# A change to a kernel

A Trainium2 kernel in raw Bass. Each change is traced through the code before it is run; then its result is given, and at the end why.

## The inputs

The reference program's inputs, by name, type and shape:

~~~text
x: float32 [1, 2048, 256]
ctx_2048: float32 [1, 1601, 512]
mask_S_fk1: float32 [2048]
mask_S_fk0: float32 [2048]
L0_xattn_Wq: float32 [256, 1024]
L0_xattn_Wk: float32 [512, 1024]
L0_xattn_Wv: float32 [512, 1024]
L0_xattn_Wo: float32 [1024, 256]
L0_xattn_bo: float32 [256]
L0_xattn_token_indices_A: int32 [2]
L0_xattn_token_indices_B: int32 [2]
L1_xattn_wq: float32 [256, 256]
L1_xattn_wk: float32 [512, 64]
L1_xattn_wv: float32 [512, 64]
L1_xattn_wo: float32 [256, 256]
L1_xattn_norm_w: float32 [256]
L2_xattn_Wq: float32 [256, 1024]
L2_xattn_Wk: float32 [512, 1024]
L2_xattn_Wv: float32 [512, 1024]
L2_xattn_Wo: float32 [1024, 256]
L2_xattn_bo: float32 [256]
L2_xattn_token_indices_A: int32 [2]
L2_xattn_token_indices_B: int32 [2]
L3_xattn_Wq: float32 [256, 1024]
L3_xattn_Wk: float32 [512, 1024]
L3_xattn_Wv: float32 [512, 1024]
L3_xattn_Wo: float32 [1024, 256]
L3_xattn_bo: float32 [256]
L3_xattn_token_indices_A: int32 [2]
L3_xattn_token_indices_B: int32 [2]
~~~

## The kernel

This version passes the check below. Parts that the changes do not touch are left out, as marked.

~~~python
from contextlib import ExitStack
import numpy as np
import concourse.bass as bass
from concourse import mybir
from concourse.alu_op_type import AluOpType as ALU
F32 = mybir.dt.float32
F32R = mybir.dt.float32r
I32 = mybir.dt.int32
ACT = mybir.ActivationFunctionType
AX = mybir.AxisListType
P128 = 128
BIG, HEADS, D = 3, 16, 64
GROUPS, D1 = 4, 16
ROUNDS = HEADS // GROUPS
NQ, NK, C, CC = 2048, 1601, 256, 512
PAIRS = HEADS // 2
QT, KT = NQ // P128, -(-NK // P128)
KREST = NK - (KT - 1) * P128
KP = NK + 1
KCH = [(0, 402), (402, 400), (802, 400), (1202, 400)]
JQ = NQ // 512
CT, CCT = C // P128, CC // P128
SUNITS = QT * len(KCH)
SUPPRESS, SCALE, EPS = 20.0, 0.125, 1e-5
NROWS = 5
NONE = 4096
SCALE1 = D1 ** -0.5
QD = 32
MROW = 3 * QD + D1
NP = 7
HU = KT * JQ
QITEMS = PAIRS * JQ
SROWS = D + 4
MXROW = SROWS
NSTG = 11
S_FROM, S_TO = 7, 23
ROW_ITEM = S_TO + 1
QUADS = BIG * PAIRS // 4
NW = BIG * PAIRS + 2
def rows_of(t):
    return KREST if t == KT - 1 else P128
def words(ap):
    return ap.bitcast(F32)
def part(n, j, parts=4):
    return range(n * j // parts, n * (j + 1) // parts)
PV = [range(t, min(t + 2, KT)) for t in range(0, KT, 2)]
STEPS = len(PV)
ROW_STEP = STEPS - 2
BEFORE_ROW = sum(len(PV[g + 1]) for g in range(ROW_STEP)) * JQ
def units(h, g):
    ahead = 0 if g + 1 < STEPS else 1
    return [(ahead, t, j) for t in PV[(g + 1) % STEPS] for j in range(JQ)] if h + ahead < HEADS else []
def s_tiles(h, g, u):
    if g >= ROW_STEP:
        v = u + (JQ * len(PV[ROW_STEP + 1]) if g > ROW_STEP else 0)
        return 2, (part(SUNITS, v, HU) if h + 2 < HEADS else range(0))
    v = JQ * sum(len(PV[i + 1]) for i in range(g)) + u
    if h + 1 >= HEADS:
        return 1, range(0)
    return 1, (part(SUNITS, v, BEFORE_ROW) if h == 0 else part(SUNITS, HU - BEFORE_ROW + v, HU))
def q_tiles(q):
    return part(SUNITS, q - S_FROM, S_TO - S_FROM) if S_FROM <= q < S_TO else range(0)
def o_item(h, g, u):
    if h % 2 == 1 and h >= 3 and g < 2 and u % 2 == 0:
        return 4 * g + u // 2
    return None
def takes_row(h, g, u):
    return g == ROW_STEP and u == 0 and h + 1 < HEADS
def takes_sums(h, g):
    return g == 1 and h > 0
def dve_tiles(h):
    return [1, 2] if h + 1 < HEADS else [1, 2] + list(range(5, KT - 2))
def pool_tiles(h):
    return list(range(3, KT if h + 1 < HEADS else 5))
def z_banks(H):
    return H + H // HEADS
def adds_before(tiles, H):
    return sum(2 * len(tiles(i % HEADS)) for i in range(H))
def group_o_item(h, g, u):
    return 4 * g + u // 2 if h % GROUPS == 1 and h > GROUPS and g < 2 and u % 2 == 0 else None
def group_q_item(h, g, u):
    return 2 * g + u // 4 if h % GROUPS == 2 and h + GROUPS < HEADS + 2 and g < 2 and u % 4 == 1 else None
# ... lines 83 to 104 left out
RING = ring_order()
RING_AT = {k: i for i, k in enumerate(RING)}
DVE_AT = {}
# ... lines 108 to 110 left out
def before_order():
    out = [("x", i, 0) for i in range(QT // 2)] + [("c", t, 0) for t in range(KT)]
    out += [("k", m, c) for m in range(2) for c in range(4)] + [("g", i, 0) for i in range(4)]
    for qd in range(QUADS):
        out += [("v", qd, t) for t in range(KT)]
        out += [("k", 2 + 4 * qd + i, c) for i in range(4) for c in range(4)]
    return out
# ... lines 118 to 133 left out
GRING = group_order()
GRING_AT = {k: i for i, k in enumerate(GRING)}
GDVE_AT = {}
# ... lines 137 to 139 left out
BEFORE = before_order()
BEFORE_AT = {k: i for i, k in enumerate(BEFORE)}
def attention_layers(nc, a):
    with ExitStack() as ctx:
        base = 16512
        def at(name, shape, offset, dt=F32):
            return nc.alloc_sbuf_tensor_at(name, shape, dt, offset=offset)
        def sem(name):
            return ctx.enter_context(nc.semaphore(name))
        def dram(name, shape):
            return nc.dram_tensor(name, shape, F32, kind="Internal").ap()
# ... lines 151 to 170 left out
        QS = [at(f"QS{b}", [128, NQ], o + 8192 * b, F32R) for b in range(3)]
        o += 3 * 8192
        QX = [at(f"QX{b}", [128, NQ], o + 8192 * b, F32R) for b in range(2)]
        o += 2 * 8192
        KS = [at(f"KS{b}", [128, KP], o + 6432 * b, F32R) for b in range(3)]
# ... lines 176 to 178 left out
        KX = [at(f"KX{b}", [128, KP], o + 6432 * b, F32R) for b in range(2)]
# ... lines 180 to 182 left out
        P = at("P", [128, NP, JQ, 512], o)
# ... lines 184 to 186 left out
        PG = [at(f"PG{i}", [128, 512], o + 2048 * i) for i in range(NP * JQ)]
# ... lines 188 to 198 left out
        On = at("On", [128, NQ], o)
        o += 8192
        Oraw = at("Oraw", [128, 2, 512], o)
        Zs = at("Zs", [128, 512], o + 4096)
        R4 = at("R4", [128, 512], o + 6144)
        Z2 = at("Z2", [128, 2, 512], o + 4096)
        R = at("R", [128, 2, 512], o + 8192)
# ... lines 206 to 240 left out
        KG = [KS[1], KX[0], KS[0], KX[1]]
        GQ = [QX[0], QX[1], QS[2]]
# ... lines 243 to 250 left out
        def bank(name):
            return ctx.enter_context(nc.psum_tensor(name, [128, 512], F32))
        ST = [bank(f"ST{i}") for i in range(3)]
        SS = [bank(f"SS{i}") for i in range(3)]
        OA, OB = bank("OA"), bank("OB")
        OAB = [OA, OB]
        PB = ST + SS + [OA, OB]
        GS = SS + [OB]
        GB = [ST[0], ST[1], OA, OB]
# ... lines 260 to 289 left out
        pe_out, dve_out, d_out = sem("pe_out"), sem("dve_out"), sem("d_out")
        gd_k, gd_wq, gd_wo = sem("gd_k"), sem("gd_wq"), sem("gd_wo")
        act_sq, pe_sq, dve_var = sem("act_sq"), sem("pe_sq"), sem("dve_var")
        dve_inv, act_rms, g_xq = sem("dve_inv"), sem("act_rms"), sem("g_xq")
        pool_ones, dve_sel = sem("pool_ones"), sem("dve_sel")
        gpe_q, gact_q, gpe_o = sem("gpe_q"), sem("gact_q"), sem("gpe_o")
        gd_q, gd_m = [sem(f"gd_q{b}") for b in range(3)], sem("gd_m")
        gpe_s, gdve_ss = sem("gpe_s"), sem("gdve_ss")
        gdve_m, gpe_m = sem("gdve_m"), sem("gpe_m")
        gpe_st, gact_p, gpe_pv = sem("gpe_st"), sem("gact_p"), sem("gpe_pv")
        gact_o, gpe_z = sem("gact_o"), sem("gpe_z")
        gact_z, gdve_r = sem("gact_z"), sem("gdve_r")
        gpool_on = sem("gpool_on")
        def wait(eng, s, value):
            if value > 0:
                eng.wait_ge(s, value)
        def wait_bank(eng, at):
            if at < len(PB):
                return
            kind, n, c = BEFORE[at - len(PB)]
            if kind == "x":
                eng.wait_ge(act_set, n + 1)
            elif kind == "c":
                eng.wait_ge(dve_cl, n + 1 if n < KT - 1 else KT + 1)
            elif kind == "g":
# ... lines 315 to 321 left out
        def wait_ring(eng, at):
            if at < len(SS):
                return
            kind, n, i = RING[at - len(SS)]
            if kind == "z":
                eng.wait_ge(act_z, z_banks(n) + i + 1)
            else:
                eng.wait_ge(dve_ss, DVE_AT[kind, n, i])
        def wait_group_ring(eng, at):
            if at < len(GS):
                return
            kind, n, i = GRING[at - len(GS)]
            if kind == "z":
                eng.wait_ge(gact_z, n + 1)
            else:
                eng.wait_ge(gdve_ss, GDVE_AT[kind, n, i])
        def wait_group_q(eng, rnd):
            for h in range(GROUPS * rnd, GROUPS * rnd + GROUPS):
                eng.wait_ge(gd_q[h % 3], 64 * (h // 3 + 1))
        def wait_added(eng, H, t):
            if t == 0:
                t = 1
            wait(eng, dve_a, added_by(dve_tiles, H, t))
            wait(eng, pool_a, added_by(pool_tiles, H, t))
        def added_by(tiles, H, t):
            mine = tiles(H % HEADS)
            return adds_before(tiles, H) + 2 * (mine.index(t) + 1) if t in mine else 0
        def k_stored(m):
            return 32 + 64 * (m // 2) if m % 2 == 0 else 64 * (m // 2)
        def slot(H, t):
            return (KT * (H % HEADS) + t) % NP
        def s_loaded(H):
            return sum(16 * (7 if i % HEADS == 0 else 4) for i in range(H % 3, H + 1, 3))
        def r_spread(H):
            return 128 * (H + 1 - (H + 1) // HEADS)
        def q_stored(l, q):
            return 16 * (l * len(range(q % NSTG, QITEMS, NSTG)) + q // NSTG + 1)
        block = ctx.enter_context(nc.Block())
        @block.sync
        def _(sp):
# ... lines 362 to 374 left out
            def load_wk(m):
                src = (a["gwk"], a["gwv"])[m] if m < 2 else a["wk"][m - 2, :, :, :]
                sp.dma_start(wk_raw[m % 2][:, :, :], src[:, :, :]).then_inc(d_wk[m % 2], 16)
            def load_wv(u):
                sp.dma_start(wv_raw[u % 2][:, :, :], a["wv"][u, :, :, :]).then_inc(d_wv[u % 2], 16)
            def load_wq(l, r):
                sp.dma_start(words((wqh, wql)[r][:, :, :, :]), dWq[l, r, :, :, :, :]).then_inc(d_wq, 16)
            def load_wq_raw(n):
                sp.dma_start(wq_raw[n % 2][:, :, :], a["wq"][n, :, :, :]).then_inc(d_wqr[n % 2], 16)
# ... lines 384 to 416 left out
            def next_wk(m):
                if m + 4 < NW:
                    sp.wait_ge(dve_wk, m + 3)
                    load_wk(m + 4)
# ... lines 421 to 454 left out
            def load_head_k(H):
                b, n = H % 3, H // 2
                sp.dma_start(words(KS[b][0:D, :]), dK[n, H % 2, 0, :, :]).then_inc(d_s[b], 16)
                sp.dma_start(words(KS[b][D:D + NROWS, :]), dExt[H // HEADS, :, :]).then_inc(d_s[b], 16)
            def load_head_b(H):
                sp.dma_start(words(QS[H % 3][D:SROWS, :]), dBias.rearrange("m r q -> (m r) q")).then_inc(d_s[H % 3], 16)
            def load_head_kx(H):
                sp.dma_start(words(KX[H % 2][:, :]), dK[H // 2, H % 2, :, :, :].rearrange("r d k -> (r d) k"))\
                    .then_inc(d_x[H % 2], 16)
            def wait_q(H):
                for q in range(JQ * (H // 2 % PAIRS), JQ * (H // 2 % PAIRS) + JQ):
                    sp.wait_ge(d_q[q % NSTG], q_stored(H // HEADS, q))
            def load_head_q(H):
                e = H % 2 * D
                sp.dma_start(words(QS[H % 3][0:D, :]), dQ[H // 2, 1, e:e + D, :]).then_inc(d_s[H % 3], 16)
            def load_head_qx(H):
                e = H % 2 * D
                for r in range(2):
                    sp.dma_start(words(QX[H % 2][r * D:r * D + D, :]), dQ[H // 2, r, e:e + D, :]).then_inc(d_x[H % 2], 16)
            def load_v(n):
                sp.dma_start(Vp[n % 2][:, :, :], dV[n, :, :, :]).then_inc(d_v[n % 2], 16)
            def load_wo(n):
                sp.dma_start(wo[n % 2][:, :], a["wo"][n, :, :]).then_inc(d_wo[n % 2], 16)
            def max_row(H):
                sp.wait_ge(dve_ss, DVE_AT["m", H, 0])
                sp.dma_start(words(QS[H % 3][MXROW:MXROW + 1, :]).rearrange("o (t p) -> o t p", p=128),
                             words(mrow[:, :])).then_inc(d_m, 16)
            def spread(H):
                sp.wait_ge(dve_r, z_banks(H) + 1)
                wait(sp, pool_on, 4 * H)
                for j in range(JQ):
                    for half in range(2):
                        r = 64 * (j % 2) + 32 * half
                        sp.dma_start(R[r:r + 32, j // 2, :], R4[32 * j:32 * j + 32, :]).then_inc(d_r, 16)
            def q_phase(l):
# ... lines 490 to 500 left out
                for q in range(QITEMS):
                    n = QITEMS * l + q
                    sp.wait_ge(pool_ql, n + 1)
                    sp.dma_start(dQ[n0 + q // JQ, :, :, q % JQ * 512:q % JQ * 512 + 512].rearrange("r d q -> d r q"),
                                 words(stq[q % NSTG][:, :, :])).then_inc(d_q[q % NSTG], 16)
                    if q == 10 and l == 0:
                        load_head_kx(0)
                    if q == 13:
                        wait_q(H0)
                        load_head_qx(H0)
                    if q == 16 and l == 0:
                        load_head_k(1)
                        load_head_b(1)
                    if q == 18:
                        load_head_q(H0 + 1)
                    if q == 22 and l == 0:
                        load_v(0)
                    if q == ROW_ITEM:
# ... lines 519 to 534 left out
            def head(l, h):
# ... lines 536 to 552 left out
                if h + 2 < HEADS:
                    wait_q(H + 2)
                    load_head_qx(H + 2)
                if h % 2 == 1 and H + 4 < end:
                    sp.wait_ge(pe_pv, KT * (H + 1))
                    load_v(H // 2 + 2)
                if h % 2 == 1 and h >= 3 and H + 2 < end:
                    sp.wait_ge(pe_o, 8 * (H // 2))
                    load_wo(H // 2 + 1)
            def stack(to, hi, lo, order, done):
                for i, r in enumerate(order):
                    rows = QD if i < 3 else D1
                    src = (hi, lo)[r]
                    sp.dma_start(words(to[i * QD:i * QD + rows, :]), src[0:rows, :]).then_inc(done, 16)
            def group_q(h):
                g = h % GROUPS
                if g == 0:
                    sp.wait_ge(gdve_ss, GDVE_AT["q", h // GROUPS, JQ - 1])
                q = slice(g * QD, g * QD + QD)
                stack(GQ[h % 3], words(Q4hi[q, :]), words(Q4lo[q, :]), (0, 1, 0, 1), gd_q[h % 3])
            def group_max(h):
                sp.wait_ge(gdve_ss, GDVE_AT["m", h, 0])
                sp.dma_start(words(GQ[h % 3][MROW:MROW + 1, :]).rearrange("o (t p) -> o t p", p=128),
                             words(mrow[:, :])).then_inc(gd_m, 16)
            def group_layer():
                sp.wait_ge(pe_st, HU * HEADS)
                sp.dma_start(gwq[:, :, :], a["gwq"][0, :, :, :]).then_inc(gd_wq, 16)
                sp.dma_start(gwo[:, :], a["gwo"][0, :, :]).then_inc(gd_wo, 16)
                sp.wait_ge(pool_ones, GROUPS)
                for g in range(GROUPS):
                    k = slice(g * QD, g * QD + QD)
                    stack(KG[g], dKG[0, k, :], dKG[1, k, :], (0, 0, 1, 1), gd_k)
                for h in range(3):
                    group_q(h)
                group_max(0)
                for h in range(HEADS):
                    if h + 1 < HEADS:
                        group_max(h + 1)
                    if h % GROUPS == 0 and h + GROUPS < HEADS:
                        sp.wait_ge(gpe_q, h + GROUPS)
                        sp.dma_start(gwq[:, :, :], a["gwq"][h // GROUPS + 1, :, :, :]).then_inc(gd_wq, 16)
                    if h % GROUPS == 1 and h > GROUPS:
                        sp.wait_ge(gpe_o, 8 * (h // GROUPS))
                        sp.dma_start(gwo[:, :], a["gwo"][h // GROUPS, :, :]).then_inc(gd_wo, 16)
                    if h == HEADS - 3:
                        sp.wait_ge(gpe_q, 4 * ROUNDS)
                        for r in range(2):
                            load_wq(1, r)
                        for n in range(PAIRS, PAIRS + 2):
                            load_v(n)
                            load_wo(n)
                    sp.wait_ge(gpe_st, (h + 1) * HU)
                    if h + 3 < HEADS:
                        group_q(h + 3)
                    if h == HEADS - 4:
                        load_head_k(HEADS)
                    if h == HEADS - 3:
                        load_head_kx(HEADS)
                    if h == HEADS - 2:
                        load_head_k(HEADS + 2)
                for b in range(3):
                    sp.wait_ge(gd_q[b], 64 * len(range(b, HEADS, 3)))
                for H in range(HEADS, HEADS + 3):
                    load_head_b(H)
                load_head_kx(HEADS + 1)
                sp.wait_ge(gpe_o, 8 * ROUNDS)
                load_head_k(HEADS + 1)
            for l in range(BIG):
                q_phase(l)
                for h in range(HEADS):
                    head(l, h)
                if l == 0:
                    group_layer()
            for t in range(0, QT, 4):
                sp.wait_ge(dve_out, t + 4)
                sp.dma_start(a["out"][t * 128:(t + 4) * 128, :].rearrange("(t p) c -> p t c", p=128),
                             x_out[:, t:t + 4, :]).then_inc(d_out, 16)
            sp.wait_ge(d_out, 16 * QT // 4)
        @block.gpsimd
        def _(gp):
# ... lines 633 to 642 left out
            gp.wait_ge(act_g, 4)
            gp.memset(Vg[:, :, :].rearrange("p t (g d) -> p (t g) d", g=GROUPS)[:, :, D1:QD], 1.0).then_inc(pool_vg, 1)
            def divide(H, j):
                c, r, e = j // 2, slice(64 * (j % 2), 64 * (j % 2) + 64), H % 2
                if H % HEADS == HEADS - 1:
                    gp.wait_ge(dve_r, z_banks(H) + c + 1)
                else:
                    gp.wait_ge(d_r, r_spread(H))
                gp.wait_ge(act_o, 2 * H + c + 1)
                wait(gp, pe_o, 8 * (H // 2))
                wait(gp, pool_on, 4 * H + j)
                gp.tensor_tensor(On[64 * e:64 * e + 64, j * 512:(j + 1) * 512], Oraw[r, c, :], R[r, c, :], ALU.mult)\
                    .then_inc(pool_on, 1)
            def head(H):
                first = adds_before(pool_tiles, H)
                for t in range(3, KT):
                    k = rows_of(t)
                    if H % HEADS > 0 and t in (7, 8, 9, 10):
                        gp.wait_ge(pool_a, first + 2 * min(t - 3, len(pool_tiles(H % HEADS))))
                        divide(H - 1, t - 7)
                        gp.wait_ge(pool_on, 4 * H - 3 + t - 7)
                    if t not in pool_tiles(H % HEADS):
                        continue
                    for c in range(2):
                        q = slice(2 * c, 2 * c + 2)
                        out = acc[H % 2][0:k, q, :]
                        gp.wait_ge(act_p, HU * H + JQ * t + 2 * c + 2)
                        if t == 3:
                            gp.wait_ge(dve_a, added_by(dve_tiles, H, 2) - 1 + c)
                        else:
                            gp.wait_ge(pool_a, first + 2 * (t - 4) + c + 1)
                        gp.tensor_tensor(out, out, P[0:k, slot(H, t), q, :], ALU.add).then_inc(pool_a, 1)
            def group_divide(h):
                g = h % GROUPS
                gp.wait_ge(gdve_r, h + 1)
                if g == 0 and h > 0:
                    gp.wait_ge(gpe_o, 8 * (h // GROUPS))
                for j in range(JQ):
                    q = slice(j * QD, j * QD + QD)
                    gp.tensor_tensor(On[g * QD:g * QD + QD, j * 512:(j + 1) * 512], Oraw[q, h % 2, :], R[q, h % 2, :],
                                     ALU.mult).then_inc(gpool_on, 1)
            def group_layer():
                gp.wait_ge(pe_st, HU * HEADS)
                gp.wait_ge(pool_on, 4 * HEADS)
                for k in KG:
                    gp.memset(words(k[3 * QD:4 * QD, :]), 1.0).then_inc(pool_ones, 1)
                for h in range(HEADS):
                    group_divide(h)
            for l in range(BIG):
                for n in range(QITEMS * l, QITEMS * (l + 1)):
                    i = n % QITEMS % NSTG
                    gp.wait_ge(act_qw, n + 1)
# ... lines 695 to 703 left out
        def _(pe):
# ... lines 705 to 723 left out
            def project_k(m):
                pe.wait_ge(dve_wk, m + 1)
                for c, (o, w) in enumerate(KCH):
                    at, b, k = BEFORE_AT["k", m, c], m % 2, slice(o, o + w)
                    wait_bank(pe, at)
                    bank = PB[at % 8][:, 0:w]
                    for ct in range(CCT):
                        pe.matmul(bank, wkh[b][:, ct, :], ch[:, ct, k], start=ct == 0, stop=False)
                        pe.matmul(bank, wkh[b][:, ct, :], cl[:, ct, k], start=False, stop=False)
                        last = pe.matmul(bank, wkl[b][:, ct, :], ch[:, ct, k], start=False, stop=ct == CCT - 1)
                    last.then_inc(pe_k, 1)
# ... lines 735 to 757 left out
            def s_tile(H, i):
                at = RING_AT["s", H, i]
                if i == 0:
                    pe.wait_ge(d_s[H % 3], s_loaded(H))
                wait_ring(pe, at)
                qt, (o, w) = i // len(KCH), KCH[i % len(KCH)]
                pe.matmul(SS[at % 3][:, 0:w], QS[H % 3][0:SROWS, qt * 128:(qt + 1) * 128], KS[H % 3][0:SROWS, o:o + w],
                          start=True, stop=True).then_inc(pe_s, 1)
            def transpose_max(H):
                at = RING_AT["m", H, 0]
                pe.wait_ge(dve_m, H + 1)
                wait_ring(pe, at)
                pe.transpose(SS[at % 3][0:QT, 0:128], negm[:, :], ident[:, :]).then_inc(pe_m, 1)
            def scores(H, t, j):
                n, k = HU * H + JQ * t + j, rows_of(t)
                if t == 0 and j == 0:
                    pe.wait_ge(d_x[H % 2], 48 * (H // 2 + 1))
                    pe.wait_ge(d_m, 16 * (H + 1))
                u = n % (HU * HEADS)
                if u < 3:
                    pe.wait_ge(act_qw, QITEMS * (H // HEADS) + max(i for i in range(QITEMS) if i % 3 == n % 3) + 1)
                wait(pe, act_p, n - 2)
                bank, q = ST[n % 3][0:k, :], slice(j * 512, (j + 1) * 512)
                pe.matmul(bank, KX[H % 2][:, t * 128:t * 128 + k], QX[H % 2][:, q], start=True, stop=False)
                pe.matmul(bank, KS[H % 3][0:MXROW + 1, t * 128:t * 128 + k], QS[H % 3][0:MXROW + 1, q],
                          start=False, stop=True).then_inc(pe_st, 1)
            def values(H, t):
                k, e, n = rows_of(t), H % 2, H // 2
                if t == 0:
                    pe.wait_ge(d_v[n % 2], 16 * (n // 2 + 1))
                    wait(pe, act_o, 2 * H)
                for j in range(JQ):
                    r = 64 * (j % 2)
                    last = pe.matmul(OAB[j // 2][r:r + 64, :], Vp[n % 2][0:k, t, 64 * e:64 * e + 64],
                                     P[0:k, slot(H, t), j, :], start=t == 0, stop=t == KT - 1)
                last.then_inc(pe_pv, 1)
            def sums(H):
                at = RING_AT["z", H, 0]
                wait_added(pe, H, KT - 1)
                wait_ring(pe, at)
                for j in range(JQ):
                    last = pe.matmul(SS[at % 3][32 * j:32 * j + 32, :], ones[:, 0:32], acc[H % 2][:, j, :],
                                     start=True, stop=True)
                last.then_inc(pe_z, 1)
# ... lines 802 to 815 left out
            def output(n, i):
                at, ct, j = RING_AT["o", n, i], i % CT, i // CT
                if i == 0:
                    pe.wait_ge(d_wo[n % 2], 16 * (n // 2 + 1))
                if ct == 0:
                    pe.wait_ge(pool_on, 4 * (2 * n + 1) + j + 1)
                wait_ring(pe, at)
                pe.matmul(SS[at % 3][:, :], wo[n % 2][:, ct * 128:(ct + 1) * 128], On[:, j * 512:(j + 1) * 512],
                          start=True, stop=True).then_inc(pe_o, 1)
            def q_phase(l):
                H0 = l * HEADS
                wait(pe, act_p, HU * H0)
                pe.wait_ge(d_wq, 32 * (l + 1))
                for q in range(QITEMS):
# ... lines 830 to 832 left out
                    if q >= 3:
                        pe.wait_ge(act_qw, n - 2)
                    if l == 0 and q < 4:
                        for b in (q,) if q < 3 else range(3, 8):
                            wait_bank(pe, 8 + max(i for i in range(len(BEFORE)) if i % 8 == b))
# ... lines 838 to 852 left out
            def head(l, h):
                H = l * HEADS + h
                for g in range(STEPS):
# ... lines 856 to 865 left out
                    for t in PV[g]:
                        values(H, t)
                    if h + 1 == HEADS and g + 1 == STEPS:
                        last_sums(H)
                    if takes_sums(h, g):
                        sums(H - 1)
            def end(l):
                for i in range(8):
                    output(l * PAIRS + PAIRS - 1, i)
            def group_project(rnd, j):
                at = GRING_AT["q", rnd, j]
                pe.wait_ge(gd_wq, 16 * (rnd + 1))
                if rnd == 0:
                    pe.wait_ge(g_xq, j + 1)
                wait_group_ring(pe, at)
                for ct in range(CT):
                    last = pe.matmul(GS[at % 4][:, :], gwq[:, ct, :], xq[:, ct, j * 512:(j + 1) * 512],
                                     start=ct == 0, stop=ct == CT - 1)
                last.then_inc(gpe_q, 1)
            def group_s(h, i):
                at = GRING_AT["s", h, i]
                if i == 0:
                    pe.wait_ge(gd_q[h % 3], 64 * (h // 3 + 1))
                wait_group_ring(pe, at)
                qt, (o, w) = i // len(KCH), KCH[i % len(KCH)]
                pe.matmul(GS[at % 4][:, 0:w], GQ[h % 3][0:MROW, qt * 128:(qt + 1) * 128],
                          KG[h % GROUPS][0:MROW, o:o + w], start=True, stop=True).then_inc(gpe_s, 1)
            def group_transpose_max(h):
                at = GRING_AT["m", h, 0]
                pe.wait_ge(gdve_m, h + 1)
                wait_group_ring(pe, at)
                pe.transpose(GS[at % 4][0:QT, 0:128], negm[:, :], ident[:, :]).then_inc(gpe_m, 1)
            def group_scores(h, t, j):
                n, k = HU * h + JQ * t + j, rows_of(t)
                if t == 0 and j == 0:
                    pe.wait_ge(gd_m, 16 * (h + 1))
                wait(pe, gact_p, n - 2)
                pe.matmul(ST[n % 3][0:k, :], KG[h % GROUPS][0:MROW + 1, t * 128:t * 128 + k],
                          GQ[h % 3][0:MROW + 1, j * 512:(j + 1) * 512], start=True, stop=True).then_inc(gpe_st, 1)
            def group_values(h, t):
                k, g = rows_of(t), h % GROUPS
                if t == 0:
                    wait(pe, gact_o, h)
                for j in range(JQ):
                    last = pe.matmul(OA[j * QD:j * QD + QD, :], Vg[0:k, t, g * QD:g * QD + QD],
                                     PG[slot(h, t) * JQ + j][0:k, :], start=t == 0, stop=t == KT - 1)
                last.then_inc(gpe_pv, 1)
            def group_sums(h):
                at = GRING_AT["z", h, 0]
                pe.wait_ge(gact_o, h + 1)
                wait_group_ring(pe, at)
                pe.matmul(GS[at % 4][:, :], sel[:, :], Oraw[:, h % 2, :], start=True, stop=True).then_inc(gpe_z, 1)
            def group_output(rnd, i):
                at, ct, j = GRING_AT["o", rnd, i], i % CT, i // CT
                if i == 0:
                    pe.wait_ge(gd_wo, 16 * (rnd + 1))
                if ct == 0:
                    pe.wait_ge(gpool_on, 4 * GROUPS * rnd + 4 * (GROUPS - 1) + j + 1)
                wait_group_ring(pe, at)
                pe.matmul(GS[at % 4][:, :], gwo[:, ct * 128:(ct + 1) * 128], On[:, j * 512:(j + 1) * 512],
                          start=True, stop=True).then_inc(gpe_o, 1)
            def group_head(h):
# ... lines 928 to 944 left out
            def group_layer():
                pe.wait_ge(act_p, HU * HEADS)
                pe.wait_ge(act_o, 2 * HEADS)
                for j in range(JQ):
                    pe.wait_ge(act_sq, j + 1)
                    for ct in range(CT):
                        last = pe.matmul(GB[j][:, :], ones[:, :], PG[2 * j + ct][:, :], start=ct == 0, stop=ct == CT - 1)
                    last.then_inc(pe_sq, 1)
                pe.wait_ge(dve_ss, DVE_AT["o", PAIRS - 1, 7])
                pe.wait_ge(dve_var, JQ)
                for j in range(JQ):
                    group_project(0, j)
                pe.wait_ge(gd_k, 16 * 4 * GROUPS)
                for i in range(SUNITS):
                    group_s(0, i)
                group_transpose_max(0)
                for t in PV[0]:
                    for j in range(JQ):
                        group_scores(0, t, j)
                pe.wait_ge(pool_vg, 1)
                pe.wait_ge(dve_sel, 4)
                for h in range(HEADS):
                    group_head(h)
                group_sums(HEADS - 1)
                for i in range(8):
                    group_output(ROUNDS - 1, i)
# ... lines 971 to 986 left out
        def _(act):
            def copy(out, in_):
                return act.activation(out, in_, ACT.Copy)
            def wait_stored(l, slots):
                for i in slots:
                    act.wait_ge(d_q[i], q_stored(l, max(range(i, QITEMS, NSTG))))
            def split_x(l, j):
                if l == 0 and j == 0:
                    act.wait_ge(d_ext, 32 * BIG)
                q = slice(j * 512, j * 512 + 512)
                copy(xh[:, :, q], xacc[:, :, q]).then_inc(act_xh, 1)
# ... lines 998 to 1006 left out
            def split_wk(m):
                act.wait_ge(d_wk[m % 2], 16 * (m // 2 + 1))
                wait(act, pe_k, 4 * (m - 1))
                copy(wkh[m % 2][:, :, :], wk_raw[m % 2][:, :, :]).then_inc(act_wk, 1)
            def split_wv(u):
                act.wait_ge(d_wv[u % 2], 16 * (u // 2 + 1))
                wait(act, pe_v, KT * (u // 4))
                copy(wvh[:, :, u % 4, :], wv_raw[u % 2][:, :, :]).then_inc(act_wv, 1)
            def split_wq(n):
                act.wait_ge(d_wqr[n % 2], 16 * (n // 2 + 1))
                wait(act, d_wqo[n % 2], 32 * (n // 2))
                copy(wqs_h[n % 2][:, :, :], wq_raw[n % 2][:, :, :]).then_inc(act_wq, 1)
            def take_k(m):
                for c, (o, w) in enumerate(KCH):
                    act.wait_ge(pe_k, 4 * m + c + 1)
                    bank = PB[BEFORE_AT["k", m, c] % 8]
                    if m == 1:
                        copy(vt[:, o:o + w], bank[:, 0:w]).then_inc(act_k, 1)
                    else:
                        if c == 0 and m >= 2:
                            wait(act, d_k[m % 2], k_stored(m - 2))
                        copy(skh[m % 2][:, o:o + w], bank[:, 0:w]).then_inc(act_k, 1)
            for m in range(2):
# ... lines 1030 to 1043 left out
            for qd in range(QUADS):
                wait(act, d_sv, 64 * qd)
                for t in range(KT):
                    k = rows_of(t)
# ... lines 1048 to 1073 left out
            def take_o(H):
                act.wait_ge(pe_pv, KT * (H + 1))
                for c in range(2):
                    if H % HEADS > 0:
                        act.wait_ge(pool_on, 4 * H - 2 + 2 * c)
                    copy(Oraw[:, c, :], OAB[c][:, :]).then_inc(act_o, 1)
            def take_z(H):
                act.wait_ge(pe_z, z_banks(H) + 1)
                wait(act, dve_r, z_banks(H))
                copy(Zs[:, :], SS[RING_AT["z", H, 0] % 3][:, :]).then_inc(act_z, 1)
            def take_last_z(H):
                act.wait_ge(dve_r, z_banks(H))
                act.wait_ge(d_r, r_spread(H - 1))
                for c in range(2):
                    act.wait_ge(pe_z, z_banks(H) + c + 1)
                    copy(Z2[:, c, :], SS[RING_AT["z", H, c] % 3][:, :]).then_inc(act_z, 1)
            def q_phase(l):
                H0 = l * HEADS
# ... lines 1092 to 1113 left out
            def head(l, h):
                H = l * HEADS + h
# ... lines 1116 to 1121 left out
                if h == 0:
                    wait_stored(l, range(5))
                if h + 1 == HEADS:
                    take_last_z(H)
                take_o(H)
            def group_hi(rnd, j):
                act.wait_ge(gpe_q, 4 * rnd + j + 1)
                if rnd > 0 and j == 0:
                    wait_group_q(act, rnd - 1)
                copy(Q4hi[:, j * 512:(j + 1) * 512], GS[GRING_AT["q", rnd, j] % 4][:, :]).then_inc(gact_q, 1)
            def group_take_z(h):
                act.wait_ge(gpe_z, h + 1)
                wait(act, gdve_r, h - 1)
                copy(Z2[:, h % 2, :], GS[GRING_AT["z", h, 0] % 4][:, :]).then_inc(gact_z, 1)
            def group_take_o(h):
                act.wait_ge(gpe_pv, KT * (h + 1))
                wait(act, gpe_z, h - 1)
                wait(act, gpool_on, 4 * (h - 1))
                copy(Oraw[:, h % 2, :], OA[:, :]).then_inc(gact_o, 1)
            def group_exps(h, t, j):
                n, k, at = HU * h + JQ * t + j, rows_of(t), KT * h + t
                if j == 0 and at >= NP:
                    act.wait_ge(gpe_pv, (at - NP) + 1)
                act.wait_ge(gpe_st, n + 1)
                act.activation(PG[slot(h, t) * JQ + j][0:k, :], ST[n % 3][0:k, :], ACT.Exp, scale=SCALE1).then_inc(gact_p, 1)
            def group_head(h):
                for g in range(STEPS):
                    if takes_sums(h, g - 1):
                        group_take_z(h - 1)
                    for u, (on, t, j) in enumerate(units(h, g)):
                        group_exps(h + on, t, j)
                        if group_q_item(h, g, u) is not None:
                            group_hi(h // GROUPS + 1, group_q_item(h, g, u))
                group_take_o(h)
            def group_layer():
                act.wait_ge(pe_pv, KT * HEADS)
                act.wait_ge(pe_z, z_banks(HEADS))
                for j in range(JQ):
                    act.wait_ge(dve_ss, DVE_AT["o", PAIRS - 1, 2 * j + 1])
                    for ct in range(CT):
                        last = act.activation(PG[2 * j + ct][:, :], xacc[:, ct, j * 512:(j + 1) * 512], ACT.Square)
                    last.then_inc(act_sq, 1)
                for j in range(JQ):
                    q = slice(j * 512, (j + 1) * 512)
                    act.wait_ge(dve_inv, j + 1)
                    act.activation(On[:, q], On[:, q], ACT.Sqrt).then_inc(act_rms, 1)
                for j in range(JQ):
                    group_hi(0, j)
                for t in PV[0]:
                    for j in range(JQ):
                        group_exps(0, t, j)
                for h in range(HEADS):
                    group_head(h)
                group_take_z(HEADS - 1)
# ... lines 1176 to 1182 left out
        def _(dve):
# ... lines 1184 to 1198 left out
            def split_wk(m):
                dve.wait_ge(act_wk, m + 1)
                dve.tensor_tensor(wkl[m % 2][:, :, :], wk_raw[m % 2][:, :, :], wkh[m % 2][:, :, :], ALU.subtract)\
                    .then_inc(dve_wk, 1)
            def split_wv(u):
                dve.wait_ge(act_wv, u + 1)
                dve.tensor_tensor(wvl[:, :, u % 4, :], wv_raw[u % 2][:, :, :], wvh[:, :, u % 4, :], ALU.subtract)\
                    .then_inc(dve_wv, 1)
            def split_wq(n):
                dve.wait_ge(act_wq, n + 1)
                dve.tensor_tensor(wqs_l[n % 2][:, :, :], wq_raw[n % 2][:, :, :], wqs_h[n % 2][:, :, :], ALU.subtract)\
                    .then_inc(dve_wq, 1)
            def take_k(m):
                for c, (o, w) in enumerate(KCH):
                    dve.wait_ge(act_k, 4 * m + c + 1)
                    bank = PB[BEFORE_AT["k", m, c] % 8]
                    dve.tensor_tensor(skl[m % 2][:, o:o + w], bank[:, 0:w], skh[m % 2][:, o:o + w], ALU.subtract)\
                        .then_inc(dve_k, 1)
            def key_rows(l):
# ... lines 1218 to 1242 left out
                dve.wait_ge(dve_tok, n + 6)
                wait(dve, d_ext, 32 * l)
                dve.tensor_scalar(ext[:, :], hit2[:, :], first_row[:, 0:1], None, ALU.add).then_inc(dve_ext, 1)
            for m in range(2):
# ... lines 1247 to 1253 left out
            def split_x(l, j):
                q = slice(j * 512, j * 512 + 512)
                dve.wait_ge(act_xh, JQ * l + j + 1)
                dve.tensor_tensor(xl[:, :, q], xacc[:, :, q], xh[:, :, q], ALU.subtract).then_inc(dve_xl, 1)
# ... lines 1258 to 1270 left out
            def s_max(H, i):
                dve.wait_ge(pe_s, SUNITS * H + i + 1)
                w, c = KCH[i % len(KCH)][1], i % len(KCH)
                dve.tensor_reduce(mpart[H % 2][:, i // len(KCH), c:c + 1], SS[RING_AT["s", H, i] % 3][:, 0:w],
                                  AX.X, ALU.max).then_inc(dve_ss, 1)
            def head_max(H):
                dve.wait_ge(dve_ss, DVE_AT["s", H, SUNITS - 1])
                wait(dve, pe_m, H)
                dve.tensor_reduce(negm[:, :], mpart[H % 2][:, :, :], AX.X, ALU.max, negate=True).then_inc(dve_m, 1)
            def max_row(H):
                dve.wait_ge(pe_m, H + 1)
                wait(dve, d_m, 16 * H)
                dve.tensor_copy(mrow[:, :], SS[RING_AT["m", H, 0] % 3][0:QT, 0:128]).then_inc(dve_ss, 1)
            def add(H, t):
                k = rows_of(t)
                for c in range(2):
# ... lines 1287 to 1289 left out
                    if t == 1:
                        wait(dve, pe_z, z_banks(H - 1))
                        dve.tensor_tensor(out, P[:, slot(H, 0), q, :], P[:, slot(H, 1), q, :], ALU.add).then_inc(dve_a, 1)
                    else:
# ... lines 1294 to 1298 left out
            def reciprocals(H):
                dve.wait_ge(act_z, z_banks(H) + 1)
                wait(dve, d_r, r_spread(H - 1))
                dve.reciprocal(R4[:, :], Zs[:, :]).then_inc(dve_r, 1)
            def last_reciprocals(H, c):
                dve.wait_ge(act_z, z_banks(H) + c + 1)
                dve.wait_ge(pool_on, 4 * H)
                dve.reciprocal(R[:, c, :], Z2[:, c, :]).then_inc(dve_r, 1)
            def add_output(n, i):
                dve.wait_ge(pe_o, 8 * n + i + 1)
                x, bank = xacc[:, i % CT, i // CT * 512:i // CT * 512 + 512], SS[RING_AT["o", n, i] % 3]
                if n % PAIRS == 0:
                    dve.wait_ge(d_small, 16 * (BIG + 1))
                    dve.scalar_tensor_tensor(x, bank[:, :], bo[:, n // PAIRS, i % CT:i % CT + 1], x, ALU.add, ALU.add)\
                        .then_inc(dve_ss, 1)
                else:
                    dve.tensor_tensor(x, bank[:, :], x, ALU.add).then_inc(dve_ss, 1)
            def q_phase(l):
                H0 = l * HEADS
                if l > 0:
                    split_x(l, JQ - 1)
                for q in range(QITEMS):
                    for i in q_tiles(q):
                        s_max(H0, i)
                    if q == ROW_ITEM:
                        head_max(H0)
                        max_row(H0)
            def head(l, h):
                H = l * HEADS + h
                for g in range(STEPS):
                    for u in range(len(units(h, g))):
# ... lines 1330 to 1334 left out
                        for i in tiles:
                            s_max(H + ahead, i)
                    if g == ROW_STEP - 1 and h + 1 < HEADS:
                        head_max(H + 1)
                    if h + 1 < HEADS:
                        for t in dve_tiles(h)[g:g + 1]:
                            add(H, t)
                    else:
                        for t in PV[g]:
                            if t in dve_tiles(h):
                                add(H, t)
                    if h > 0 and g == 2:
                        reciprocals(H - 1)
            def end(l):
                H, n = l * HEADS + HEADS - 1, l * PAIRS + PAIRS - 1
                for c in range(2):
                    last_reciprocals(H, c)
                for i in range(8):
                    add_output(n, i)
                    if l == 1 and i % 2 == 1 and i > 1:
                        split_x(l + 1, (i - 3) // 2)
            def group_lo(rnd, j):
                q = slice(j * 512, (j + 1) * 512)
                dve.wait_ge(gact_q, 4 * rnd + j + 1)
                dve.tensor_tensor(Q4lo[:, q], GS[GRING_AT["q", rnd, j] % 4][:, :], Q4hi[:, q], ALU.subtract).then_inc(gdve_ss, 1)
            def group_s_max(h, i):
                w, c = KCH[i % len(KCH)][1], i % len(KCH)
                dve.wait_ge(gpe_s, h * SUNITS + i + 1)
                dve.tensor_reduce(mpart[h % 2][:, i // len(KCH), c:c + 1], GS[GRING_AT["s", h, i] % 4][:, 0:w],
                                  AX.X, ALU.max).then_inc(gdve_ss, 1)
            def group_head_max(h):
                dve.wait_ge(gdve_ss, GDVE_AT["s", h, SUNITS - 1])
                wait(dve, gpe_m, h)
                dve.tensor_reduce(negm[:, :], mpart[h % 2][:, :, :], AX.X, ALU.max, negate=True).then_inc(gdve_m, 1)
            def group_max_row(h):
                dve.wait_ge(gpe_m, h + 1)
                wait(dve, gd_m, 16 * h)
                dve.tensor_copy(mrow[:, :], GS[GRING_AT["m", h, 0] % 4][0:QT, 0:128]).then_inc(gdve_ss, 1)
            def group_reciprocals(h):
                dve.wait_ge(gact_z, h + 1)
                wait(dve, gpool_on, 4 * (h - 1))
                dve.reciprocal(R[:, h % 2, :], Z2[:, h % 2, :]).then_inc(gdve_r, 1)
            def group_add(rnd, i):
                ct, j = i % CT, i // CT
                dve.wait_ge(gpe_o, 8 * rnd + i + 1)
                x = xacc[:, ct, j * 512:(j + 1) * 512]
                dve.tensor_tensor(x, GS[GRING_AT["o", rnd, i] % 4][:, :], x, ALU.add).then_inc(gdve_ss, 1)
            def group_head(h):
                for g in range(STEPS):
                    for u in range(len(units(h, g))):
                        if takes_row(h, g, u):
                            group_max_row(h + 1)
                        if group_o_item(h, g, u) is not None:
                            group_add(h // GROUPS - 1, group_o_item(h, g, u))
                        if group_q_item(h, g, u) is not None:
                            group_lo(h // GROUPS + 1, group_q_item(h, g, u))
                        ahead, tiles = s_tiles(h, g, u)
                        for i in tiles:
                            group_s_max(h + ahead, i)
                    if g == ROW_STEP - 1 and h + 1 < HEADS:
                        group_head_max(h + 1)
                    if g == 2 and h > 0:
                        group_reciprocals(h - 1)
            def group_layer():
                for j in range(GROUPS):
                    dve.tensor_scalar(sel[:, j * QD:(j + 1) * QD], ones[:, 0:QD], ident[:, j * QD + D1:j * QD + D1 + 1],
                                      None, ALU.mult).then_inc(dve_sel, 1)
                dve.wait_ge(d_small, 64)
                def scaled(j):
                    q = slice(j * 512, (j + 1) * 512)
                    dve.wait_ge(act_rms, j + 1)
                    for ct in range(CT):
                        last = dve.scalar_tensor_tensor(xq[:, ct, q], xacc[:, ct, q], nw[:, ct:ct + 1], On[:, q],
                                                        ALU.mult, ALU.mult)
                    last.then_inc(g_xq, 1)
                for j in range(JQ):
                    q = slice(j * 512, (j + 1) * 512)
                    dve.wait_ge(pe_sq, j + 1)
                    dve.tensor_scalar(rawQ[:, q], GB[j][:, :], 1.0 / C, EPS, ALU.mult, ALU.add).then_inc(dve_var, 1)
                    dve.wait_ge(dve_var, j + 1)
                    dve.reciprocal(On[:, q], rawQ[:, q]).then_inc(dve_inv, 1)
                    if j > 0:
                        scaled(j - 1)
                scaled(JQ - 1)
                for j in range(JQ):
                    group_lo(0, j)
                for i in range(SUNITS):
                    group_s_max(0, i)
                group_head_max(0)
                group_max_row(0)
                for h in range(HEADS):
                    group_head(h)
                group_reciprocals(HEADS - 1)
                for i in range(8):
                    group_add(ROUNDS - 1, i)
                    if i % 2 == 1 and i > 1:
                        split_x(1, (i - 3) // 2)
            for l in range(BIG):
# ... lines 1433 to 1441 left out
def kernel(**inp):
# ... lines 1443 to 1452 left out
    for l, k in enumerate(big):
# ... lines 1454 to 1458 left out
        A, B = np.asarray(inp[k + "token_indices_A"]), np.asarray(inp[k + "token_indices_B"])
# ... lines 1460 to 1462 left out
    def quadrants(w):
        out = np.zeros((w.shape[0], GROUPS, QD), f)
        out[:, :, :D1] = w
        return np.ascontiguousarray(out.reshape(-1, P128, GROUPS * QD).transpose(1, 0, 2))
    gq = np.asarray(inp["L1_xattn_wq"]).reshape(C, GROUPS, ROUNDS, D1)
    gwq = np.stack([quadrants(gq[:, :, r]) for r in range(ROUNDS)] + [quadrants(gq[:, :, 0])])
    gwo = np.zeros((ROUNDS, GROUPS, QD, C), f)
    gwo[:, :, :D1] = np.asarray(inp["L1_xattn_wo"]).reshape(GROUPS, ROUNDS, D1, C).transpose(1, 0, 2, 3)
    def columns(w, n):
        w = w.reshape(BIG, n, P128, PAIRS, 2 * D).transpose(0, 3, 2, 1, 4).reshape(BIG * PAIRS, P128, n, 2 * D)
        return np.ascontiguousarray(np.concatenate([w, w[:1]]))
    def vectors(v):
        return np.ascontiguousarray(v.reshape(BIG, CT, P128).transpose(0, 2, 1))
    wo = wo.reshape(BIG * PAIRS, 2 * D, C)
    arrays = {
# ... lines 1478 to 1482 left out
        "bo": vectors(bo), "tok": tok,
        "gwk": quadrants(np.asarray(inp["L1_xattn_wk"]).reshape(CC, GROUPS, D1)),
        "gwv": quadrants(np.asarray(inp["L1_xattn_wv"]).reshape(CC, GROUPS, D1)),
        "gwq": gwq, "gwo": gwo.reshape(ROUNDS, P128, C),
        "nw": np.ascontiguousarray(np.asarray(inp["L1_xattn_norm_w"]).reshape(CT, P128).T),
        "key": np.tile(np.minimum(np.arange(KP), NK - 1).astype(f), (NROWS, 1)),
    }
    nc = bacc.Bacc("TRN2", target_bir_lowering=False, num_devices=1)
    aps = {k: nc.dram_tensor(f"in_{k}", v.shape, mybir.dt.from_np(v.dtype), kind="ExternalInput").ap()
           for k, v in arrays.items()}
    aps["out"] = nc.dram_tensor("out", (NQ, C), F32, kind="ExternalOutput").ap()
# ... lines 1494 to 1497 left out
~~~

## The check

Each version is built for the chip and then run in the instruction-level simulator with its race detector on. The run must end, and the outputs must be finite and agree with the reference within bounds. A version can fail by a data race, a semaphore race, a deadlock, NaN or inf, wrong values, a read of memory that it has not written, or a refusal by the build. The simulator fills memory that was never written with NaN and refuses most reads of bytes that still belong to an earlier tile.

## Change 1, to the kernel above

~~~diff
--- before.py
+++ after.py
@@ -299,6 +299,7 @@
         gpe_st, gact_p, gpe_pv = sem("gpe_st"), sem("gact_p"), sem("gpe_pv")
         gact_o, gpe_z = sem("gact_o"), sem("gpe_z")
         gact_z, gdve_r = sem("gact_z"), sem("gdve_r")
+        gd_z, gd_r = sem("gd_z"), sem("gd_r")
         gpool_on = sem("gpool_on")
         def wait(eng, s, value):
             if value > 0:
@@ -574,6 +575,13 @@
                 sp.wait_ge(gdve_ss, GDVE_AT["m", h, 0])
                 sp.dma_start(words(GQ[h % 3][MROW:MROW + 1, :]).rearrange("o (t p) -> o t p", p=128),
                              words(mrow[:, :])).then_inc(gd_m, 16)
+            def group_denominators(h):
+                rows = Oraw[D1::QD, h % 2, :].rearrange("j (a b) -> j a b", b=D1)
+                sp.wait_ge(gact_o, h + 1)
+                wait(sp, gdve_r, h - 1)
+                sp.dma_start(R[:, h % 2, 0:D1], rows).then_inc(gd_z, 16)
+                sp.wait_ge(gdve_r, h + 1)
+                sp.dma_start(rows, R[:, h % 2, D1:2 * D1]).then_inc(gd_r, 16)
             def group_layer():
                 sp.wait_ge(pe_st, HU * HEADS)
                 sp.dma_start(gwq[:, :, :], a["gwq"][0, :, :, :]).then_inc(gd_wq, 16)
@@ -586,6 +594,10 @@
                     group_q(h)
                 group_max(0)
                 for h in range(HEADS):
+                    if h > 0:
+                        group_denominators(h - 1)
+                        if h + 2 < HEADS:
+                            group_q(h + 2)
                     if h + 1 < HEADS:
                         group_max(h + 1)
                     if h % GROUPS == 0 and h + GROUPS < HEADS:
@@ -602,8 +614,6 @@
                             load_v(n)
                             load_wo(n)
                     sp.wait_ge(gpe_st, (h + 1) * HU)
-                    if h + 3 < HEADS:
-                        group_q(h + 3)
                     if h == HEADS - 4:
                         load_head_k(HEADS)
                     if h == HEADS - 3:
@@ -614,6 +624,7 @@
                     sp.wait_ge(gd_q[b], 64 * len(range(b, HEADS, 3)))
                 for H in range(HEADS, HEADS + 3):
                     load_head_b(H)
+                group_denominators(HEADS - 1)
                 load_head_kx(HEADS + 1)
                 sp.wait_ge(gpe_o, 8 * ROUNDS)
                 load_head_k(HEADS + 1)
@@ -674,12 +685,12 @@
                         gp.tensor_tensor(out, out, P[0:k, slot(H, t), q, :], ALU.add).then_inc(pool_a, 1)
             def group_divide(h):
                 g = h % GROUPS
-                gp.wait_ge(gdve_r, h + 1)
+                gp.wait_ge(gact_z, h + 1)
                 if g == 0 and h > 0:
                     gp.wait_ge(gpe_o, 8 * (h // GROUPS))
                 for j in range(JQ):
                     q = slice(j * QD, j * QD + QD)
-                    gp.tensor_tensor(On[g * QD:g * QD + QD, j * 512:(j + 1) * 512], Oraw[q, h % 2, :], R[q, h % 2, :],
+                    gp.tensor_tensor(On[g * QD:g * QD + QD, j * 512:(j + 1) * 512], Oraw[q, h % 2, :], Z2[q, h % 2, :],
                                      ALU.mult).then_inc(gpool_on, 1)
             def group_layer():
                 gp.wait_ge(pe_st, HU * HEADS)
@@ -912,7 +923,7 @@
                 last.then_inc(gpe_pv, 1)
             def group_sums(h):
                 at = GRING_AT["z", h, 0]
-                pe.wait_ge(gact_o, h + 1)
+                pe.wait_ge(gd_r, 16 * (h + 1))
                 wait_group_ring(pe, at)
                 pe.matmul(GS[at % 4][:, :], sel[:, :], Oraw[:, h % 2, :], start=True, stop=True).then_inc(gpe_z, 1)
             def group_output(rnd, i):
@@ -1131,7 +1142,7 @@
                 copy(Q4hi[:, j * 512:(j + 1) * 512], GS[GRING_AT["q", rnd, j] % 4][:, :]).then_inc(gact_q, 1)
             def group_take_z(h):
                 act.wait_ge(gpe_z, h + 1)
-                wait(act, gdve_r, h - 1)
+                wait(act, gpool_on, 4 * (h - 1))
                 copy(Z2[:, h % 2, :], GS[GRING_AT["z", h, 0] % 4][:, :]).then_inc(gact_z, 1)
             def group_take_o(h):
                 act.wait_ge(gpe_pv, KT * (h + 1))
@@ -1371,9 +1382,9 @@
                 wait(dve, gd_m, 16 * h)
                 dve.tensor_copy(mrow[:, :], GS[GRING_AT["m", h, 0] % 4][0:QT, 0:128]).then_inc(gdve_ss, 1)
             def group_reciprocals(h):
-                dve.wait_ge(gact_z, h + 1)
-                wait(dve, gpool_on, 4 * (h - 1))
-                dve.reciprocal(R[:, h % 2, :], Z2[:, h % 2, :]).then_inc(gdve_r, 1)
+                dve.wait_ge(gd_z, 16 * (h + 1))
+                wait(dve, gd_r, 16 * (h - 1))
+                dve.reciprocal(R[:, h % 2, D1:2 * D1], R[:, h % 2, 0:D1]).then_inc(gdve_r, 1)
             def group_add(rnd, i):
                 ct, j = i % CT, i // CT
                 dve.wait_ge(gpe_o, 8 * rnd + i + 1)
@@ -1393,7 +1404,7 @@
                             group_s_max(h + ahead, i)
                     if g == ROW_STEP - 1 and h + 1 < HEADS:
                         group_head_max(h + 1)
-                    if g == 2 and h > 0:
+                    if g == 0 and h > 0:
                         group_reciprocals(h - 1)
             def group_layer():
                 for j in range(GROUPS):
~~~

### Trace

1. The hunks in order.
   - Two semaphores, `gd_z` and `gd_r`, are added.
   - `group_denominators(h)` is added on the sync queue. It copies rows of `Oraw[:, h % 2]` to `R[:, h % 2, 0:16]`, and later `R[:, h % 2, 16:32]` back to those rows.
   - The layer loop calls it with `h - 1`, then `group_q(h + 2)`; the old `group_q(h + 3)` goes. A last call comes after the loop.
   - `group_divide` waits on `gact_z` and multiplies by `Z2`.
   - `group_sums` waits on `gd_r`.
   - `group_take_z` waits on `gpool_on`.
   - `group_reciprocals` works on `R` columns, behind `gd_z` and `gd_r`, and moves from `g == 2` to `g == 0`.

2. Shapes. `Oraw[D1::QD, h % 2, :]` names partitions 16, 48, 80, 112 with 512 columns, and the rearrange gives [4, 32, 16]. The other side is [128, 16]; both hold 2048 fp32. Dim 0 alone steps partitions on each side; the later dims stay inside a 2048-byte row. That meets the Trainium skill's SBUF page, by which partitions come from dim 0 only. Does the builder accept [4, 32, 16] against [128, 16]? `group_max` already pairs [1, 16, 128] with [16, 128], so ranks may differ, though only by a unit dim there. A residual doubt stays; element order is j, a, b on both sides, so partition 32j + a holds columns 16a to 16a + 15, and the return copy inverts it.

3. Values. `Vg` columns D1 to QD are 1.0, so rows 16 to 31 of each quadrant of `Oraw` hold the sum of exps. Row 16 becomes the reciprocal. `sel[p, m]` is taken from `ident[:, j*QD + D1]`, so column m selects row 16 of its own quadrant; the matmul spreads reciprocals over 32 rows. `Z2` then holds 1/sum, and `Oraw * Z2` divides. Row 16 of `On` becomes 1/sum squared, where it was 1. `gwo[:, :, :D1]` is the only part filled in, so those rows meet zero weights, and the values are finite. The arithmetic is right.

4. Bytes written before read. `gd_z` for h follows `gact_o >= h + 1`; the reciprocal waits `gd_z >= 16*(h + 1)`; the return copy waits `gdve_r >= h + 1`; the PE waits `gd_r >= 16*(h + 1)`; ACT waits `gpe_z`, Pool `gact_z`. Each link is a semaphore on completion. `group_sums` loses its `gact_o` wait, but `gd_r` implies it through the sync queue's own wait.

5. Reuse of halves, trip h = 5 (half 1, previous user 3).
   - `R[:, 1, 0:16]`: the copy waits `gdve_r >= 4`, so reciprocal 3 has read it.
   - `R[:, 1, 16:32]`: reciprocal 5 waits `gd_r >= 64`, so copy 3 has read it.
   - `Z2[:, 1]`: `group_take_z(5)` waits `gpool_on >= 16`, so divides 0 to 3 are done.
   - `Oraw[:, 1]`: `group_take_o(5)` waits `gpe_z >= 4` and `gpool_on >= 16`. Sums 3 had waited for copy 3, so the copies are covered too.

6. Can two DMAs on `gd_z` or `gd_r` overlap, which the Trainium skill's DMA page warns makes a count ambiguous? For `gd_z`, the sync queue waits `gdve_r >= h + 1` before going on, and that reciprocal waited for the full count. For `gd_r`, copy h + 1 follows `gact_o >= h + 2`. ACT runs `group_take_z(h)` at g = 2 of head h + 1, before `group_take_o(h + 1)`; it waits `gpe_z >= h + 1`, and sums h waited `gd_r >= 16*(h + 1)`. So copy h is complete first.

7. Entry from the first big layer. `R` was last read by Pool's `divide(15, j)`. Pool waits `pool_on >= 64` before the memsets that raise `pool_ones`, and the sync queue waits `pool_ones >= 4` before any group copy. The first DMA into `R` is ordered after those reads. The DVE's first write to `R` follows `gd_z`, so it inherits that order.

8. Exit into the next layer. Pool now reads `Z2` last, and `Zs` and `R4` lie on `Z2`. ACT's `take_z(16)` waits `pe_z`; the PE issues `sums(16)` after `group_output(3, i)`, whose wait reaches `gpool_on >= 64`. Thus divide 15 precedes the write of `Zs`, and `R4` follows `act_z`. The spread into `R` waits for `dve_r` of those reciprocals, behind PE work after `gd_r >= 256`.

9. The moved `group_q`. The index is the same: old trip h - 1 loaded h + 2 after `gpe_st >= h*HU`; new trip h does so with that wait already passed. The overwritten buffer (h - 1) % 3 is free, since the scores of h - 1 are complete. At h = 1 it loads head 3, at 7 head 9, at 13 head 15; the guard stops at 14. Row 112, written by `group_max`, lies outside rows 0 to 111.

10. Does the delay close a cycle? At trip h the sync queue waits `gact_o >= h`, raised at the end of ACT head h - 1, then `gdve_r >= h`, raised by the DVE after step 0 of head h. Step 0 of the DVE takes maxima of head h + 1, whose queries were issued at trip h - 1, or before the loop. Head h + 2's queries are needed only from `ROW_STEP`; `group_max(h + 1)` follows the DVE's `ROW_STEP`. The PE needs `gd_r` at `takes_sums`, g = 1, after the DVE's step 0. The PE body of `group_head` is left out, so this ordering rests on `takes_sums` and the ACT body.

11. Special trips. Head 5 has output items at g = 0 and 1, needing divide 3; its z was taken in head 4. Divide 4 waits `gpe_o >= 8`, met by those items. `group_hi(1, 0)` in head 2 waits `gd_q` of heads 0 to 3; head 3 is loaded at trip 1, behind reciprocal 0 in head 1. `group_q(4)` at trip 2 waits for `("q", 1, 3)`, which the DVE produces in head 2 at g = 1, needing nothing behind it on the sync queue.

12. The tail. After the loop the sync queue waits `gd_q`, loads biases, then runs `group_denominators(15)`: `gact_o >= 16` comes from ACT's last `group_take_o`, and the DVE runs `group_reciprocals(15)` after its loop. The PE's `group_sums(15)` waits `gd_r >= 256`. Only afterwards does the sync queue wait `gpe_o >= 32`, so no wait precedes its own cause.

13. Weighing. No race, value fault or cycle was found in the printed lines. The riskiest new access is the return copy into `Oraw`, against the PE and Pool readers; `pe.wait_ge(gd_r, 16 * (h + 1))` closes it. The remaining risk is a build refusal over the DMA's unequal dims, then an unseen order in the PE's `group_head`. The forecast is a pass.

Verdict before the run: it passes the check (chance of passing: 80 in 100).

### Result

The version passed the check. It also gave the right result on a Trainium2 chip.

## Why change 1 passed

A near version deadlocked:

~~~text
DeadlockException: Deadlock detected!
simulate(): machine quiescent with 42 timeline(s) still parked — deadlock:
  core 0 I-1168: parked on SemWait { wait: SyncWait { sync_type: semaphore, id: 207, ant_name: Some("gdve_ss"), wait_mode: sem_ge_imm, wait_value: Some(233), wait_reg: None }, receive_overhead_ns: 0 }
  core 0 I-16274: parked on SemWait { wait: SyncWait { sync_type: semaphore, id: 207, ant_name: Some("gdve_ss"), wait_mode: sem_ge_imm, wait_value: Some(226), wait_reg: None }, receive_overhead_ns: 29 }
[cut]
~~~

From that version to this one:

~~~diff
--- before.py
+++ after.py
@@ -597,4 +597,6 @@
                     if h > 0:
                         group_denominators(h - 1)
+                        if h + 2 < HEADS:
+                            group_q(h + 2)
                     if h + 1 < HEADS:
                         group_max(h + 1)
@@ -613,6 +615,4 @@
                             load_wo(n)
                     sp.wait_ge(gpe_st, (h + 1) * HU)
-                    if h + 3 < HEADS:
-                        group_q(h + 3)
                     if h == HEADS - 4:
                         load_head_k(HEADS)
~~~

It holds because the sync queue issues `group_denominators(h - 1)` before `group_q(h + 2)`.

The delicate query load is `group_q(4)`, which runs `sp.wait_ge(gdve_ss, GDVE_AT["q", h // GROUPS, JQ - 1])`. The printed DVE loops put that increment in head 2 at `g == 1`, `u == 5`. By then the count is 199 for round 0's four query items and the maxima and rows of heads 0 to 2, plus 30 maxima of head 3, plus 4 query items: 233.

In the near version `group_q(4)` stood at the end of trip 1. The DVE reaches `group_reciprocals(1)` at the end of step 0 of head 2, with 199 + 24 + 2 = 225 increments done, and waits for `gd_z` 32. That copy is in `group_denominators(1)`, at trip 2, behind `group_q(4)`.

The message's wait for 233 is thus likely the sync queue. Its wait for 226 fits something needing the DVE's next maximum. It names no engine.

Now the copy goes first, the reciprocal completes, and the DVE reaches 233. Earlier, `group_q(h + 3)` was safe because `group_reciprocals` waited on `gact_z`, not on a sync-queue copy. The rule comes from the code: each queue passes its waits in order.

The trace in hindsight. The forecast was right. Step 11 decided it: `group_q(4)` "at trip 2 waits for ("q", 1, 3)" with nothing needed behind it on the sync queue; the near version lacked that order. Step 9 treated the move as a buffer question only, and the trace did not say that the old place would deadlock. The pass settles step 2's doubt over [4, 32, 16] against [128, 16], and that the unseen PE order closes no cycle there. The separate chip result was also right. Step 10 rested on the left-out PE body of `group_head`, and step 11's output items rest on it too.

To carry over. When a change routes an engine's input through copies on a queue that also waits for that engine's later increments, check that each copy is issued before the wait that needs the engine to have got past it.
